# A change to a kernel

A Trainium2 kernel in raw Bass. Each change is traced through the code before it is run; then its result is given, and at the end why.

## The inputs

The reference program's inputs, by name, type and shape:

~~~text
x: float32 [16, 128, 256]
ctx_1024: float32 [16, 128, 256]
L0_xattn_Wq: float32 [256, 256]
L0_xattn_bq: float32 [256]
L0_xattn_Wk: float32 [256, 256]
L0_xattn_bk: float32 [256]
L0_xattn_Wv: float32 [256, 256]
L0_xattn_bv: float32 [256]
L0_xattn_Wo: float32 [256, 256]
L0_xattn_bo: float32 [256]
L0_ffn_wr: float32 [256, 8]
L0_ffn_br: float32 [8]
L0_ffn_w1: float32 [8, 256, 1024]
L0_ffn_b1: float32 [8, 1024]
L0_ffn_w2: float32 [8, 1024, 256]
L0_ffn_b2: float32 [8, 256]
~~~

## The kernel

This version passes the check below. Parts that the changes do not touch are left out, as marked.

~~~python
from contextlib import ExitStack
import concourse.bass as bass
from concourse import mybir
ALU = mybir.AluOpType
ACT = mybir.ActivationFunctionType
AX_X = mybir.AxisListType.X
F32 = mybir.dt.float32
F16 = mybir.dt.float16
BF16 = mybir.dt.bfloat16
I32 = mybir.dt.int32
class Batch:
    def __init__(self, half, parity):
        self.half, self.p, self.n = half, parity, half * 2 + parity
def cross_attention_moe_kernel(nc, x, ctxT, wqT, bqT, wkT, bkT, wvT, bv, woT, bo, wr, br, w1, b1T, w2, b2, out):
    NB, S, D = x.shape
    P = 128
    KC = D // P
    HEADS = 16
    HD = D // HEADS
    HG = P // HD
    QUAD = 4
    NQ = HEADS // QUAD
    E, _, F = w1.shape
    FC = F // P
    NTOK = NB * S
    TILES = NTOK // P
    SLOTS = (NTOK + E * (P - 1)) // P
    SLOTS_W = SLOTS + SLOTS % 2
    EPS = 1e-5
    SCALE = float(HD) ** -0.5
    NEWTON_STEPS = 3
    NEWTON_OPS = 3 + 3 * NEWTON_STEPS
    RSQRT_MAGIC = 0x5F3759DF
    OUT_OF_BOUNDS = 2 * NTOK
    PARTS = 3
    PRODUCTS = PARTS * (PARTS + 1) // 2
    SR = PRODUCTS * HD
    SCAN = (NB - 1).bit_length()
    assert S == P and D == KC * P and E * TILES == P
    with ExitStack() as ctx:
        def sb(name, shape, dt=F32):
            return ctx.enter_context(nc.sbuf_tensor(name, shape, dt))
        def psum(name, shape, dt=F32):
            return ctx.enter_context(nc.psum_tensor(name, shape, dt))
        def sem(name):
            return ctx.enter_context(nc.semaphore(name))
# ... lines 47 to 60 left out
        before = sb("before", [P, P], F16)
# ... lines 62 to 76 left out
        kT = sb("kT", [P, KC, P])
        q_parts = sb("q_parts", [P, PARTS, KC * P], BF16)
        k_parts = sb("k_parts", [P, PARTS, KC * P], BF16)
        stacks = sb("stacks", [P, 2, HG, KC, P], BF16)
        q_stack, k_stack = stacks[:, 0], stacks[:, 1]
# ... lines 82 to 111 left out
        PAD = E
# ... lines 113 to 131 left out
        s_idx = sb("s_idx", [P, 2, 1], I32)
        spare = v_diag[:].rearrange("p b c h s -> p (b c h s)")
        gathered = spare[:, 0:4 * D].rearrange("p (b d) -> p b d", b=2)
        xeT = spare[:, 4 * D:6 * D].rearrange("p (b c s) -> p b c s", b=2, c=KC)
        hT = spare[:, 6 * D:6 * D + F].rearrange("p (c s) -> p c s", c=FC)
        h_sb = probsT[:].rearrange("p b k -> p (b k)")
        y_sb = record[:, 0].rearrange("p (b d) -> p b d", b=2)
        x1_b2 = record[:, 1].rearrange("p (b d) -> p b d", b=2)
        b2_sb = stacks[:].rearrange("p o h c s -> p (o h c s)").bitcast(F32)[:, 0:E * D]
        banks = [psum(f"bank{i}", [P, 512]) for i in range(8)]
        S_BANK, O_BANK, T_BANK = banks[0:3], banks[3], banks[4:6]
        Y_BANK = banks[2:4]
        BANK_A, BANK_B = banks[6], banks[7]
        records = nc.dram_tensor("records", [NTOK, 2 * D], F32).ap()
        q_turn, k_turn = (nc.dram_tensor(n, [PARTS * HD, HG * KC * P], BF16).ap() for n in ("q_turn", "k_turn"))
        names = """consts_pool consts_dve wq_in wk_in wv_in wo_in wr_in bias_in w1_in w2_in b2_in
            xb_done k_split q_split k_parted q_parted k_turned q_turned k_stacked q_stacked k_ready v_ready v_taken xT_ready xT_taken q_ready q_taken
            stats1 aggr1 stats2 aggr2 newton xn_done xn2_done scores_ready max_done neg_done exp_done
            probsT_ready probsT_taken values_weighed recip_done recip_d_done rT_ready rT_taken oT_done
            y_ready x1_done x2T_ready x2T_taken logits_ready logits_taken
            onehot_done rank_ready seen_done code_done hot_done total_ready table ids_T_ready ids_T_done
            ids_ready ids_taken index_done slots_done
            idx_copied scattered xeT_ready xeT_taken h_ready h_taken hT_ready gelu_done ye_ready ye_done
            b2_done""".split()
        sm = {n: sem(n) for n in names}
        x_in = [sem("x_in0"), sem("x_in1")]
        ctx_in = [sem("ctx_in0"), sem("ctx_in1")]
        record_out = [sem("record_out0"), sem("record_out1")]
        gathered_in = [sem("gathered_in0"), sem("gathered_in1")]
        y_out = [sem("y_out0"), sem("y_out1")]
        STACKED = 16 * PARTS
        def held(eng, value):
            return value if isinstance(value, int) else eng.to_reg(value)
        def steps(eng, first, step, last):
            first()
            step(Batch(0, 0), Batch(0, 1), Batch(1, 0), None)
            with eng.Fori(0, NB // 2 - 2) as j:
                step(Batch(j, 1), Batch(j + 1, 0), Batch(j + 1, 1), Batch(j, 0))
                step(Batch(j + 1, 0), Batch(j + 1, 1), Batch(j + 2, 0), Batch(j, 1))
            h = NB // 2 - 1
            step(Batch(h - 1, 1), Batch(h, 0), Batch(h, 1), Batch(h - 1, 0))
            step(Batch(h, 0), Batch(h, 1), None, Batch(h - 1, 1))
            step(Batch(h, 1), None, None, Batch(h, 0))
            last(Batch(h, 1))
        def slots(eng, body):
            assert SLOTS % 2 == 1
            body(0, 0, 0)
            with eng.Fori(0, SLOTS // 2) as j:
                body(j * 2 + 1, 1, j)
                body(j * 2 + 2, 0, j + 1)
        block = ctx.enter_context(nc.Block())
        @block.sync
        def _(sp):
            def load(b):
                sp.dma_start(ctx_sb[:, b.p], ctxT[bass.ds(b.n, 1)].rearrange("o (c p) s -> p (o c) s", p=P)).then_inc(ctx_in[b.p], 16)
                sp.dma_start(x_sb[:, b.p], x[bass.ds(b.n, 1)].rearrange("o p d -> p (o d)")).then_inc(x_in[b.p], 16)
            def turn_parts(b, parts, turned, split, parted, turn):
                out = turned.rearrange("(t d) (h f) -> t h d f", t=PARTS, h=HG)
                for i in range(PARTS):
                    if i == 0:
                        sp.wait_ge(sm[split], b.n + 1)
                    else:
                        sp.wait_ge(sm[parted], b.n * PARTS + (i + 1))
                    sp.dma_start(out[i], parts[:, i]).then_inc(sm[turn], 16)
            def stack(b, dst, turned, turn, stacked, is_q):
                done, scored = held(sp, (b.n + 1) * STACKED), held(sp, b.n * NQ)
                sp.wait_ge(sm[turn], done)
                if not (isinstance(b.n, int) and b.n == 0):
                    sp.wait_ge(sm["scores_ready"], scored)
                row = 0
                for i in range(PARTS):
                    n = (PARTS - i) * HD
                    if is_q:
                        src = turned.rearrange("(t d) f -> t d f", t=PARTS)[i:i + 1].broadcast_to([PARTS - i, HD, HG * KC * P])
                    else:
                        src = turned[0:n]
                    sp.dma_start(dst[row:row + n].rearrange("p h c s -> p (h c s)"), src).then_inc(sm[stacked], 16)
                    row += n
            def make_stacks(b):
                turn_parts(b, q_parts, q_turn, "q_split", "q_parted", "q_turned")
                turn_parts(b, k_parts, k_turn, "k_split", "k_parted", "k_turned")
                stack(b, q_stack, q_turn, "q_turned", "q_stacked", True)
                stack(b, k_stack, k_turn, "k_turned", "k_stacked", False)
            def save_record(b):
                sp.wait_ge(sm["xn2_done"], b.n + 1)
                sp.dma_start(records[bass.ds(b.n * P, P), :], record[:, b.p]).then_inc(record_out[b.p], 16)
            def first():
                for b, names in ((Batch(0, 0), (("wk_in", wk_sb, wkT), ("wv_in", wv_sb, wvT), ("wq_in", wq_sb, wqT))),
                                 (Batch(0, 1), (("wo_in", wo_sb, woT),))):
                    load(b)
                    for name, dst, src in names:
                        sp.dma_start(dst[:], src.rearrange("(c p) n -> p c n", p=P)).then_inc(sm[name], 16)
                sp.dma_start(wr_sb[:], wr.rearrange("(c p) e -> p c e", p=P)).then_inc(sm["wr_in"], 16)
                make_stacks(Batch(0, 0))
            def step(b, nxt, after, prev):
                if after is not None:
                    sp.wait_ge(sm["v_ready"], b.n + 1)
                    sp.wait_ge(sm["xn_done"], b.n + 1)
                    sp.wait_ge(sm["xb_done"], b.n + 1)
                    load(after)
                if nxt is not None:
                    make_stacks(nxt)
                if prev is not None:
                    save_record(prev)
            def last(b):
                save_record(b)
                sp.dma_start(b2_sb, b2.rearrange("(o n) -> o n", o=1).broadcast_to([P, E * D])).then_inc(sm["b2_in"], 16)
            steps(sp, first, step, last)
        @block.gpsimd
        def _(pool):
            g = nc.gpsimd
            g.memset(v_diag[:], 0.0)
            g.memset(ident[:], 0.0)
            g.memset(before[:], 1.0)
            g.memset(ends[:], 0.0)
            g.memset(seen[:], 0.0).then_inc(sm["consts_pool"], 1)
            pool.wait_ge(sm["consts_pool"], 1)
            g.affine_select(out=ident[:], in_=ident[:], compare_op=ALU.not_equal, fill=1.0, base=0,
                            pattern=[[-1, P]], channel_multiplier=1)
            g.affine_select(out=before[:], in_=before[:], compare_op=ALU.is_ge, fill=0.0, base=-1,
                            pattern=[[1, P]], channel_multiplier=-1)
            g.memset(ones[:], 1.0)
            g.iota(iota_i[:], pattern=[[1, P]], base=0, channel_multiplier=0)
            g.iota(iota_part_i[:], pattern=[[1, 1]], base=0, channel_multiplier=1)
            g.iota(rev_i[:], pattern=[[-1, E]], base=E, channel_multiplier=0)
            g.iota(tok_i[:], pattern=[[P, NB]], base=1, channel_multiplier=1)
            g.iota(slot_i[:], pattern=[[1, SLOTS_W]], base=0, channel_multiplier=0).then_inc(sm["consts_pool"], 1)
            pool.wait_ge(sm["consts_pool"], 2)
            g.tensor_copy(iota_row[:], iota_i[:])
            g.tensor_copy(iota_part[:], iota_part_i[:])
            g.tensor_copy(rev[:], rev_i[:])
            g.tensor_copy(tok1[:], tok_i[:])
            g.tensor_copy(slot_f[:], slot_i[:]).then_inc(sm["consts_pool"], 1)
            def add_bo(b, used):
                pool.wait_ge(x_in[b.p], (b.half + 1) * 16)
                if used is not None:
                    pool.wait_ge(sm["x1_done"], used.n + 1)
                g.tensor_tensor(xb_sb[:, b.p], x_sb[:, b.p], bo_sb[:], ALU.add).then_inc(sm["xb_done"], 1)
            def split(b, whole, parts, split, parted):
                flat = whole[:].rearrange("p c s -> p (c s)")
                pool.wait_ge(sm[split], b.n + 1)
                g.tensor_tensor(flat, flat, parts[:, 0], ALU.subtract).then_inc(sm[parted], 1)
                rest = held(pool, b.n * PARTS + 1)
                pool.wait_ge(sm["consts_pool"], 3)
                pool.wait_ge(sm[parted], rest)
                g.tensor_copy(parts[:, 1], flat).then_inc(sm[parted], 1)
                pool.wait_ge(sm[parted], b.n * PARTS + 2)
                g.tensor_tensor(parts[:, 2], flat, parts[:, 1], ALU.subtract).then_inc(sm[parted], 1)
            def first():
                b = Batch(0, 0)
                pool.wait_ge(sm["bias_in"], 16 * 6)
                split(b, kT, k_parts, "k_split", "k_parted")
                split(b, qT, q_parts, "q_split", "q_parted")
                add_bo(b, None)
            def step(b, nxt, after, prev):
                if nxt is not None:
                    split(nxt, qT, q_parts, "q_split", "q_parted")
                    split(nxt, kT, k_parts, "k_split", "k_parted")
                    add_bo(nxt, prev)
            steps(pool, first, step, lambda b: None)
            def scatter(s, p, j):
                if not (isinstance(j, int) and j == 0):
                    pool.wait_ge(y_out[p], j * 16)
                g.tensor_copy(s_idx[:, p], scatter_i[:, bass.ds(s, 1)]).then_inc(sm["scattered"], 1)
                count = held(pool, s + 1)
                pool.wait_ge(sm["index_done"], 2)
                pool.wait_ge(sm["scattered"], count)
                pool.wait_ge(sm["ye_done"], count)
                g.indirect_dma_start(out=out[:, :], out_offset=bass.IndirectOffsetOnAxis(ap=s_idx[:, p], axis=0),
                                     in_=y_sb[:, p], in_offset=None, bounds_check=NTOK - 1, oob_is_err=False)\
                    .then_inc(y_out[p], 16)
            def gather(s, p, wait_used=True):
                if wait_used:
                    pool.wait_ge(sm["b2_done"], s - 1)
                    pool.wait_ge(sm["xeT_taken"], s - 1)
                g.tensor_copy(g_idx[:, p], gather_i[:, bass.ds(s, 1)]).then_inc(sm["idx_copied"], 1)
                copied = held(pool, s + 1)
                pool.wait_ge(sm["index_done"], 2)
                pool.wait_ge(sm["idx_copied"], copied)
                g.indirect_dma_start(out=gathered[:, p], out_offset=None, in_=records[:, :],
                                     in_offset=bass.IndirectOffsetOnAxis(ap=g_idx[:, p], axis=0))\
                    .then_inc(gathered_in[p], 16)
# ... lines 314 to 335 left out
        def _(act):
            a = nc.scalar
            def rep(v, n):
                return v.rearrange("(o n) -> o n", o=1).broadcast_to([P, n])
            act.dma_start(bk_sb[:], bkT).then_inc(sm["bias_in"], 16)
            act.dma_start(bq_sb[:], bqT).then_inc(sm["bias_in"], 16)
            act.dma_start(bv_sb[:], rep(bv, D)).then_inc(sm["bias_in"], 16)
            act.dma_start(bo_sb[:], rep(bo, D)).then_inc(sm["bias_in"], 16)
            act.dma_start(br_sb[:], rep(br, E)).then_inc(sm["bias_in"], 16)
            act.dma_start(b1_sb[:], b1T).then_inc(sm["bias_in"], 16)
            def load_expert(b):
                e = bass.ds(b.half, 1)
                if b.p == 0:
                    act.dma_start(w1_sb[:, e].rearrange("p o c f -> p (o c) f"),
                                  w1[e].rearrange("o (c p) f -> p (o c) f", p=P)).then_inc(sm["w1_in"], 16)
                else:
                    act.dma_start(w2_sb[:, e].rearrange("p o c d -> p (o c) d"),
                                  w2[e].rearrange("o (c p) d -> p (o c) d", p=P)).then_inc(sm["w2_in"], 16)
            def exps(b, q):
                act.wait_ge(sm["neg_done"], b.n * NQ + (q + 1))
                for i in range(QUAD):
                    h = QUAD * q + i
                    ins = a.activation(probs[:, h], S_BANK[q % 3][:, P * i:P * (i + 1)], ACT.Exp, scale=SCALE,
                                       bias=neg_max[:, h:h + 1], accum_out=sums[:, b.p, h:h + 1])
                ins.then_inc(sm["exp_done"], 1)
            def take_split(b, ready, turned, split, bank, bias, whole, parts):
                act.wait_ge(sm[ready], b.n + 1)
                if not (isinstance(b.n, int) and b.n == 0):
                    act.wait_ge(sm[turned], b.n * STACKED)
                for c in range(KC):
                    a.activation(parts[:, 0, P * c:P * (c + 1)], bank[:, P * c:P * (c + 1)], ACT.Identity,
                                 bias=bias[:, c:c + 1])
                for c in range(KC):
                    ins = a.activation(whole[:, c], bank[:, P * c:P * (c + 1)], ACT.Identity, bias=bias[:, c:c + 1])
                ins.then_inc(sm[split], 1)
            def take_k(b):
                take_split(b, "k_ready", "k_turned", "k_split", BANK_B, bk_sb, kT, k_parts)
            def take_q(b):
                take_split(b, "q_ready", "q_turned", "q_split", BANK_A, bq_sb, qT, q_parts)
            def take_xT(b):
                act.wait_ge(sm["xT_ready"], b.n + 1)
                a.copy(xnT[:], BANK_A[:, 0:D].rearrange("p (c s) -> p c s", c=KC)).then_inc(sm["xT_taken"], 1)
            def take_x2T(b):
                act.wait_ge(sm["x2T_ready"], b.n + 1)
                a.copy(x2T[:], BANK_B[:, 0:D].rearrange("p (c s) -> p c s", c=KC)).then_inc(sm["x2T_taken"], 1)
            def take_probsT(b, q):
                act.wait_ge(sm["probsT_ready"], b.n * NQ + (q + 1))
                if q >= 2:
                    act.wait_ge(sm["values_weighed"], b.n * NQ + (q - 1))
                elif not (isinstance(b.n, int) and b.n == 0):
                    act.wait_ge(sm["values_weighed"], b.n * NQ + (q - 1))
                a.copy(probsT[:, q % 2], T_BANK[q % 2][:]).then_inc(sm["probsT_taken"], 1)
            def take_rT(b):
                act.wait_ge(sm["rT_ready"], b.n + 1)
                a.copy(recipsT[:], O_BANK[:, D:2 * D].rearrange("p (c s) -> p c s", c=KC)).then_inc(sm["rT_taken"], 1)
            def first():
                act.wait_ge(sm["bias_in"], 16 * 6)
                take_k(Batch(0, 0))
                take_xT(Batch(0, 0))
                take_q(Batch(0, 0))
            def step(b, nxt, after, prev):
                load_expert(b)
                if nxt is not None:
                    take_xT(nxt)
                exps(b, 0)
                if nxt is not None:
                    take_q(nxt)
                exps(b, 1)
                if nxt is not None:
                    take_k(nxt)
                exps(b, 2)
                take_probsT(b, 0)
                exps(b, NQ - 1)
                take_probsT(b, 1)
                take_probsT(b, 2)
                if prev is not None:
                    take_x2T(prev)
                take_probsT(b, 3)
                take_rT(b)
            def last(b):
                take_x2T(b)
            steps(act, first, step, last)
            with nc.scalar.register("slot_expert_act") as reg:
                def expert_gelu(s, p, j):
                    a.reg_load(reg, slot_e_i[0:1, bass.ds(s, 1)])
                    e = nc.s_assert_within(a.snap(reg), 0, E - 1)
                    for c in range(FC):
                        if c % 4 == 0:
                            act.wait_ge(sm["hT_ready"], s * 2 + (c // 4 + 1))
                        ins = a.activation(hT[:, c], T_BANK[c // 4][:, P * (c % 4):P * (c % 4 + 1)], ACT.Gelu,
                                           bias=b1_sb[:, bass.ds(e * FC + c, 1)])
                        if c % 4 == 3:
                            ins.then_inc(sm["gelu_done"], 1)
                act.wait_ge(sm["slots_done"], 1)
                slots(act, expert_gelu)
        @block.vector
        def _(dve):
            v = nc.vector
            LN2, LN1 = 0, 1
            def stats_of(src, col, name, count):
                count = held(dve, count)
                v.bn_stats(stats[:, col], src).then_inc(sm["stats" + name], 1)
                dve.wait_ge(sm["consts_dve"], 1)
                dve.wait_ge(sm["stats" + name], count)
                v.bn_aggr(mean_var[:, col], stats[:, col]).then_inc(sm["aggr" + name], 1)
            def stats_x(b):
                dve.wait_ge(x_in[b.p], (b.half + 1) * 16)
                if not isinstance(b.n, int) or b.n > 0:
                    dve.wait_ge(sm["xn_done"], b.n)
                stats_of(x_sb[:, b.p], LN1, "1", b.n + 1)
            def inverse_roots(turn):
                n = [0]
                def link(ins):
                    n[0] += 1
                    ins.then_inc(sm["newton"], 1)
                    dve.wait_ge(sm["newton"], turn * NEWTON_OPS + n[0])
                link(v.tensor_scalar(nw_v[:], mean_var[:, :, 1], EPS, None, ALU.add))
                link(v.tensor_scalar(nw_i[:], nw_v[:].bitcast(I32), 1, None, ALU.logical_shift_right))
                link(v.tensor_scalar(nw_y[:].bitcast(I32), nw_i[:], -1, RSQRT_MAGIC, ALU.mult, ALU.add))
                for _ in range(NEWTON_STEPS):
                    link(v.tensor_tensor(nw_t[:], nw_y[:], nw_y[:], ALU.mult))
                    link(v.scalar_tensor_tensor(out=nw_u[:], in0=nw_t[:], scalar=-0.5, in1=nw_v[:],
                                                op0=ALU.mult, op1=ALU.mult))
                    link(v.scalar_tensor_tensor(out=nw_y[:], in0=nw_u[:], scalar=1.5, in1=nw_y[:],
                                                op0=ALU.add, op1=ALU.mult))
            def normalize(dst, src, col, done):
                v.tensor_scalar(dst, src, mean_var[:, col, 0:1], nw_y[:, col:col + 1],
                                ALU.subtract, ALU.mult).then_inc(done, 1)
            def maxima(b, q):
                dve.wait_ge(sm["scores_ready"], b.n * NQ + (q + 1))
                hs = slice(QUAD * q, QUAD * (q + 1))
                v.tensor_reduce(row_max[:, hs], S_BANK[q % 3][:].rearrange("p (h k) -> p h k", k=P), AX_X,
                                ALU.max).then_inc(sm["max_done"], 1)
                dve.wait_ge(sm["max_done"], b.n * NQ + (q + 1))
                v.tensor_scalar(neg_max[:, hs], row_max[:, hs], -SCALE, None, ALU.mult).then_inc(sm["neg_done"], 1)
            def residual(b):
                dve.wait_ge(sm["y_ready"], b.n + 1)
                dve.wait_ge(sm["xb_done"], b.n + 1)
                if not isinstance(b.n, int) or b.n >= 2:
                    dve.wait_ge(record_out[b.p], b.half * 16)
                v.tensor_tensor(record[:, b.p, 0:D], BANK_A[:, 0:D], xb_sb[:, b.p], ALU.add)\
                    .then_inc(sm["x1_done"], 1)
                dve.wait_ge(sm["x1_done"], b.n + 1)
                stats_of(record[:, b.p, 0:D], LN2, "2", b.n + 1)
            def take_v(b):
                dve.wait_ge(sm["v_ready"], b.n + 1)
                for c in range(KC):
                    blocks = v_diag[:, b.p, c].rearrange("p h (i d) -> p (h i) d", d=HD)[:, ::HG + 1, :]
                    ins = v.tensor_tensor(blocks, BANK_B[:, P * c:P * (c + 1)].rearrange("p (h d) -> p h d", d=HD),
                                          bv_sb[:, P * c:P * (c + 1)].rearrange("p (h d) -> p h d", d=HD), ALU.add)
                ins.then_inc(sm["v_taken"], 1)
            def take_logits(b):
                dve.wait_ge(sm["logits_ready"], b.n + 1)
                v.tensor_tensor(logits[:, bass.ds(b.n, 1)].rearrange("p o e -> p (o e)"), BANK_A[:, 0:E], br_sb[:],
                                ALU.add).then_inc(sm["logits_taken"], 1)
            def reciprocals(b):
                dve.wait_ge(sm["exp_done"], (b.n + 1) * NQ)
                v.reciprocal(recips[:], sums[:, b.p]).then_inc(sm["recip_done"], 1)
                dve.wait_ge(sm["recip_done"], b.n + 1)
                v.tensor_copy(recips_d[:], recips[:].unsqueeze(2).broadcast_to([P, HEADS, HD]))\
                    .then_inc(sm["recip_d_done"], 1)
            def normalize_heads(b):
                dve.wait_ge(sm["rT_taken"], b.n + 1)
                dve.wait_ge(sm["values_weighed"], (b.n + 1) * NQ)
                v.tensor_tensor(oT[:, b.p], O_BANK[:, 0:D].rearrange("p (c s) -> p c s", c=KC), recipsT[:],
                                ALU.mult).then_inc(sm["oT_done"], 1)
            def first():
                v.memset(mean_var[:], 1.0).then_inc(sm["consts_dve"], 1)
                dve.wait_ge(sm["consts_dve"], 1)
                dve.wait_ge(sm["consts_pool"], 3)
                dve.wait_ge(sm["bias_in"], 16 * 6)
                b = Batch(0, 0)
                stats_x(b)
                dve.wait_ge(sm["aggr1"], 1)
                inverse_roots(0)
                normalize(xn[:], x_sb[:, 0], LN1, sm["xn_done"])
                take_v(b)
                stats_x(Batch(0, 1))
                dve.wait_ge(sm["aggr1"], 2)
                inverse_roots(1)
                dve.wait_ge(sm["xT_ready"], 1)
                normalize(xn[:], x_sb[:, 1], LN1, sm["xn_done"])
            def step(b, nxt, after, prev):
                for q in range(NQ - 1):
                    maxima(b, q)
                if prev is not None:
                    residual(prev)
                maxima(b, NQ - 1)
                if after is not None:
                    stats_x(after)
                    dve.wait_ge(sm["aggr1"], after.n + 1)
                if prev is not None:
                    dve.wait_ge(sm["aggr2"], prev.n + 1)
                inverse_roots(b.n + 2)
                if after is not None:
                    dve.wait_ge(sm["xT_ready"], b.n + 2)
                    normalize(xn[:], x_sb[:, after.p], LN1, sm["xn_done"])
                if nxt is not None:
                    take_v(nxt)
                if prev is not None:
                    normalize(record[:, prev.p, D:2 * D], record[:, prev.p, 0:D], LN2, sm["xn2_done"])
                reciprocals(b)
                if prev is not None:
                    take_logits(prev)
                normalize_heads(b)
            def last(b):
                residual(b)
                dve.wait_ge(sm["aggr2"], b.n + 1)
                inverse_roots(b.n + 3)
                normalize(record[:, b.p, D:2 * D], record[:, b.p, 0:D], LN2, sm["xn2_done"])
                take_logits(b)
            steps(dve, first, step, last)
            n = [0]
            def link(ins):
                n[0] += 1
                ins.then_inc(sm["table"], 1)
                dve.wait_ge(sm["table"], n[0])
            by_expert, by_place = [P, NB, E], [P, NB, P]
            dve.wait_ge(sm["logits_taken"], NB)
            link(v.tensor_reduce(best[:], logits[:], AX_X, ALU.max))
            link(v.tensor_tensor(keyed[:], logits[:], best[:].unsqueeze(2).broadcast_to(by_expert), ALU.is_equal))
# ... lines 557 to 562 left out
            for k in range(SCAN):
# ... lines 564 to 566 left out
                if k == SCAN - 1:
                    v.tensor_copy(seen[:, (k + 1) % 2, 1:1 + d], seen[:, k % 2, 1:1 + d]).then_inc(sm["seen_done"], 1)
                else:
                    link(v.tensor_copy(seen[:, (k + 1) % 2, 1:1 + d], seen[:, k % 2, 1:1 + d]))
            link(v.tensor_scalar(e_code[:], key[:], -float(TILES), float(E * TILES), ALU.mult, ALU.add))
# ... lines 572 to 612 left out
            with nc.vector.register("slot_expert_dve") as reg:
                def take_xe(s, p):
                    dve.wait_ge(sm["xeT_ready"], s + 1)
                    v.tensor_copy(xeT[:, p], BANK_A[:, 0:D].rearrange("p (c s) -> p c s", c=KC))\
                        .then_inc(sm["xeT_taken"], 1)
                def take_h(s):
                    for c in range(2):
                        dve.wait_ge(sm["h_ready"], s * 2 + (c + 1))
                        v.tensor_copy(h_sb[:, 512 * c:512 * (c + 1)], S_BANK[c][:]).then_inc(sm["h_taken"], 1)
                def add_b2(s, p, j):
                    v.reg_load(reg, slot_e_i[0:1, bass.ds(s, 1)])
                    e = nc.s_assert_within(v.snap(reg), 0, E - 1)
                    dve.wait_ge(gathered_in[p], (j + 1) * 16)
                    v.tensor_tensor(x1_b2[:, p], gathered[:, p, 0:D], b2_sb[:, bass.ds(e * D, D)], ALU.add)\
                        .then_inc(sm["b2_done"], 1)
                def finish(s, p, j):
                    dve.wait_ge(sm["b2_done"], s + 1)
                    dve.wait_ge(sm["ye_ready"], s + 1)
                    if not (isinstance(j, int) and j == 0):
                        dve.wait_ge(y_out[p], j * 16)
                    v.tensor_tensor(y_sb[:, p], x1_b2[:, p], Y_BANK[p][:, 0:D], ALU.add)\
                        .then_inc(sm["ye_done"], 1)
                def turn(s, p, j, more=True):
                    take_h(s + 1)
                    finish(s, p, j)
                    if more:
                        take_xe(s + 2, p)
                        dve.wait_ge(sm["ye_done"], s + 1)
                        add_b2(s + 2, p, j + 1)
# ... lines 642 to 645 left out
                take_h(0)
                turn(0, 0, 0)
                turn(1, 1, 0)
                with dve.Fori(1, SLOTS // 2 - 1) as j:
                    turn(j * 2, 0, j)
                    turn(j * 2 + 1, 1, j)
                j = SLOTS // 2 - 1
                turn(j * 2, 0, j)
                turn(j * 2 + 1, 1, j, False)
                finish(SLOTS - 1, 0, j + 1)
        @block.tensor
        def _(pe):
            t = nc.tensor
            def project_k(b):
                pe.wait_ge(ctx_in[b.p], (b.half + 1) * 16)
                for m in range(KC):
                    for c in range(KC):
                        ins = t.matmul(BANK_B[:, P * m:P * (m + 1)], wk_sb[:, c, P * m:P * (m + 1)], ctx_sb[:, b.p, c],
                                       start=(c == 0), stop=(c == KC - 1))
                ins.then_inc(sm["k_ready"], 1)
            def project_v(b):
                for c in range(KC):
                    ins = t.matmul(BANK_B[:, 0:D], ctx_sb[:, b.p, c], wv_sb[:, c], start=(c == 0), stop=(c == KC - 1))
                ins.then_inc(sm["v_ready"], 1)
            def turn_x(b):
                pe.wait_ge(sm["xn_done"], b.n + 1)
                for c in range(KC):
                    ins = t.transpose(BANK_A[:, P * c:P * (c + 1)], xn[:, P * c:P * (c + 1)], ident[:])
                ins.then_inc(sm["xT_ready"], 1)
            def project_q(b):
                pe.wait_ge(sm["xT_taken"], b.n + 1)
                for m in range(KC):
                    for c in range(KC):
                        ins = t.matmul(BANK_A[:, P * m:P * (m + 1)], wq_sb[:, c, P * m:P * (m + 1)], xnT[:, c],
                                       start=(c == 0), stop=(c == KC - 1))
                ins.then_inc(sm["q_ready"], 1)
            def scores(b, qs, first):
                if qs[0] == 0:
                    pe.wait_ge(sm["q_stacked"], (b.n + 1) * STACKED)
                    pe.wait_ge(sm["k_stacked"], (b.n + 1) * STACKED)
                for q in qs:
                    if q == NQ - 1:
                        pe.wait_ge(sm["exp_done"], b.n * NQ + 1)
                    elif q == 0 and not first:
                        pe.wait_ge(sm["exp_done"], b.n * NQ)
                    for i in range(QUAD):
                        c, h = divmod(q * QUAD + i, HG)
                        ins = t.matmul(S_BANK[q % 3][:, P * i:P * (i + 1)], q_stack[0:SR, h, c], k_stack[0:SR, h, c],
                                       start=True, stop=True)
                    ins.then_inc(sm["scores_ready"], 1)
            def project_o(b):
                pe.wait_ge(sm["oT_done"], b.n + 1)
                for c in range(KC):
                    ins = t.matmul(BANK_A[:, 0:D], oT[:, b.p, c], wo_sb[:, c], start=(c == 0), stop=(c == KC - 1))
                ins.then_inc(sm["y_ready"], 1)
            def turn_x2(b):
                pe.wait_ge(sm["xn2_done"], b.n + 1)
                for c in range(KC):
                    ins = t.transpose(BANK_B[:, P * c:P * (c + 1)], record[:, b.p, D + P * c:D + P * (c + 1)], ident[:])
                ins.then_inc(sm["x2T_ready"], 1)
            def route(b):
                pe.wait_ge(sm["x2T_taken"], b.n + 1)
                for c in range(KC):
                    ins = t.matmul(BANK_A[:, 0:E], x2T[:, c], wr_sb[:, c], start=(c == 0), stop=(c == KC - 1))
                ins.then_inc(sm["logits_ready"], 1)
            def turn_probs(b, q):
                pe.wait_ge(sm["exp_done"], b.n * NQ + (q + 1))
                if not (isinstance(b.n, int) and b.n == 0 and q < 2):
                    pe.wait_ge(sm["probsT_taken"], b.n * NQ + q - 1)
                for i in range(QUAD):
                    ins = t.transpose(T_BANK[q % 2][:, P * i:P * (i + 1)], probs[:, QUAD * q + i], ident[:])
                ins.then_inc(sm["probsT_ready"], 1)
            def weigh_values(b, q):
                pe.wait_ge(sm["probsT_taken"], b.n * NQ + (q + 1))
                for i in range(QUAD):
                    c, h = divmod(q * QUAD + i, HG)
                    ins = t.matmul(O_BANK[:, P * c:P * (c + 1)], v_diag[:, b.p, c, h], probsT[:, q % 2, P * i:P * (i + 1)],
                                   start=(h == 0), stop=(h == HG - 1))
                ins.then_inc(sm["values_weighed"], 1)
            def turn_recips(b):
                pe.wait_ge(sm["recip_d_done"], b.n + 1)
                flat = recips_d[:].rearrange("p h d -> p (h d)")
                for c in range(KC):
                    ins = t.transpose(O_BANK[:, D + P * c:D + P * (c + 1)], flat[:, P * c:P * (c + 1)], ident[:])
                ins.then_inc(sm["rT_ready"], 1)
            def first():
                b = Batch(0, 0)
                pe.wait_ge(sm["consts_pool"], 3)
                pe.wait_ge(sm["wk_in"], 16)
                project_k(b)
                turn_x(b)
                pe.wait_ge(sm["wv_in"], 16)
                pe.wait_ge(sm["k_split"], 1)
                project_v(b)
                pe.wait_ge(sm["wq_in"], 16)
                project_q(b)
                pe.wait_ge(sm["wo_in"], 16)
                pe.wait_ge(sm["wr_in"], 16)
            def step(b, nxt, after, prev):
                if nxt is not None:
                    if isinstance(b.n, int) and b.n < 2:
                        pe.wait_ge(sm["q_split"], b.n + 1)
                    else:
                        pe.wait_ge(sm["logits_taken"], b.n - 1)
                    turn_x(nxt)
                scores(b, range(NQ - 1), prev is None)
                if nxt is not None:
                    if isinstance(b.n, int) and b.n < 2:
                        pe.wait_ge(sm["v_taken"], b.n + 1)
                    else:
                        pe.wait_ge(sm["x2T_taken"], b.n - 1)
                    project_k(nxt)
                    project_q(nxt)
                scores(b, [NQ - 1], prev is None)
                turn_probs(b, 0)
                if prev is not None:
                    if nxt is not None:
                        pe.wait_ge(sm["q_split"], nxt.n + 1)
                    else:
                        pe.wait_ge(sm["logits_taken"], b.n - 1)
                    project_o(prev)
                turn_probs(b, 1)
                pe.wait_ge(sm["v_taken"], b.n + 1)
                if nxt is not None:
                    pe.wait_ge(sm["k_split"], nxt.n + 1)
                    project_v(nxt)
                weigh_values(b, 0)
                turn_probs(b, 2)
                weigh_values(b, 1)
                if prev is not None:
                    if nxt is not None:
                        pe.wait_ge(sm["v_taken"], nxt.n + 1)
                    else:
                        pe.wait_ge(sm["x2T_taken"], b.n - 1)
                    turn_x2(prev)
                turn_probs(b, 3)
                weigh_values(b, 2)
                if prev is not None:
                    pe.wait_ge(sm["x1_done"], b.n)
                    route(prev)
                weigh_values(b, 3)
                turn_recips(b)
            def last(b):
                pe.wait_ge(sm["logits_taken"], b.n)
                project_o(b)
                pe.wait_ge(sm["x2T_taken"], b.n)
                turn_x2(b)
                pe.wait_ge(sm["x1_done"], b.n + 1)
                route(b)
            steps(pe, first, step, last)
            pe.wait_ge(sm["onehot_done"], 1)
            t.matmul(BANK_B[:, 0:NB * E], before[:], onehot[:].rearrange("p b e -> p (b e)"), start=True, stop=False)
            pe.wait_ge(sm["seen_done"], 1)
            pe.wait_ge(sm["table"], 4 + 2 * SCAN)
            t.matmul(BANK_B[:, 0:NB * E], ones[:], seen[:, SCAN % 2, 0:NB].rearrange("p b e -> p (b e)"),
                     start=False, stop=True).then_inc(sm["rank_ready"], 1)
            t.matmul(BANK_A[:, 0:E], ones[:], seen[:, SCAN % 2, NB], start=True, stop=True).then_inc(sm["total_ready"], 1)
            for b in range(NB):
                pe.wait_ge(sm["hot_done"], 2 * b + 2)
                ins = t.matmul(BANK_B[:, 0:P], code_tok[:, b], place_hot[:, b], start=(b == 0), stop=(b == NB - 1))
            ins.then_inc(sm["ids_T_ready"], 1)
            pe.wait_ge(sm["ids_T_done"], 1)
            pe.wait_ge(sm["code_done"], 1)
            t.matmul(BANK_A[:, 0:SLOTS_W], ids_T[:], code_hot[:], start=True, stop=True).then_inc(sm["ids_ready"], 1)
            pe.wait_ge(sm["w1_in"], 16 * E)
            pe.wait_ge(sm["w2_in"], 16 * E)
            pe.wait_ge(sm["ids_taken"], 1)
            pe.wait_ge(sm["slots_done"], 1)
            def turn_xe(s, p, j):
                pe.wait_ge(gathered_in[p], (j + 1) * 16)
                if not (isinstance(s, int) and s == 0):
                    pe.wait_ge(sm["xeT_taken"], s)
                for c in range(KC):
                    ins = t.transpose(BANK_A[:, P * c:P * (c + 1)], gathered[:, p, D + P * c:D + P * (c + 1)], ident[:])
                ins.then_inc(sm["xeT_ready"], 1)
            def up(s, p, e):
                pe.wait_ge(sm["xeT_taken"], s + 1)
                for n in range(2):
                    for c in range(KC):
                        ins = t.matmul(S_BANK[n][:], xeT[:, p, c],
                                       w1_flat[:, bass.ds(e * (KC * F) + (c * F + 512 * n), 512)],
                                       start=(c == 0), stop=(c == KC - 1))
                    ins.then_inc(sm["h_ready"], 1)
            def turn_h(s):
                for c in range(FC):
                    if c % 4 == 0:
                        pe.wait_ge(sm["h_taken"], s * 2 + (c // 4 + 1))
                    ins = t.transpose(T_BANK[c // 4][:, P * (c % 4):P * (c % 4 + 1)], h_sb[:, P * c:P * (c + 1)],
                                      ident[:])
                    if c % 4 == 3:
                        ins.then_inc(sm["hT_ready"], 1)
            def down(s, p, e):
                for c in range(FC):
                    if c % 4 == 0:
                        pe.wait_ge(sm["gelu_done"], s * 2 + (c // 4 + 1))
                    ins = t.matmul(Y_BANK[p][:, 0:D], hT[:, c],
                                   w2_flat[:, bass.ds(e * (FC * D) + c * D, D)],
                                   start=(c == 0), stop=(c == FC - 1))
                ins.then_inc(sm["ye_ready"], 1)
# ... lines 845 to 847 left out
                def expert_of(reg, s):
                    t.reg_load(reg, slot_e_i[0:1, bass.ds(s, 1)])
                    return nc.s_assert_within(t.snap(reg), 0, E - 1)
# ... lines 851 to 874 left out
def kernel(x, ctx_1024, L0_xattn_Wq, L0_xattn_bq, L0_xattn_Wk, L0_xattn_bk, L0_xattn_Wv, L0_xattn_bv, L0_xattn_Wo,
# ... lines 876 to 880 left out
    E, F = np.asarray(L0_ffn_b1).shape
# ... lines 882 to 894 left out
    args = [nc.dram_tensor(f"in_{k}", v.shape, F32, kind="ExternalInput").ap() for k, v in arrays.items()]
    out = nc.dram_tensor("out", [x.shape[0] * x.shape[1], x.shape[2]], F32, kind="ExternalOutput").ap()
# ... lines 897 to 900 left out
~~~

## The check

Each version is built for the chip and then run in the instruction-level simulator with its race detector on. The run must end, and the outputs must be finite and agree with the reference within bounds. A version can fail by a data race, a semaphore race, a deadlock, NaN or inf, wrong values, a read of memory that it has not written, or a refusal by the build. The simulator fills memory that was never written with NaN and refuses most reads of bytes that still belong to an earlier tile.

## Change 1, to the kernel above

~~~diff
--- before.py
+++ after.py
@@ -390,19 +390,14 @@
                 a.copy(recipsT[:], O_BANK[:, D:2 * D].rearrange("p (c s) -> p c s", c=KC)).then_inc(sm["rT_taken"], 1)
             def first():
                 act.wait_ge(sm["bias_in"], 16 * 6)
-                take_k(Batch(0, 0))
-                take_xT(Batch(0, 0))
-                take_q(Batch(0, 0))
+                for b in (Batch(0, 0), Batch(0, 1)):
+                    take_k(b)
+                    take_xT(b)
+                    take_q(b)
             def step(b, nxt, after, prev):
                 load_expert(b)
-                if nxt is not None:
-                    take_xT(nxt)
                 exps(b, 0)
-                if nxt is not None:
-                    take_q(nxt)
                 exps(b, 1)
-                if nxt is not None:
-                    take_k(nxt)
                 exps(b, 2)
                 take_probsT(b, 0)
                 exps(b, NQ - 1)
@@ -411,7 +406,12 @@
                 if prev is not None:
                     take_x2T(prev)
                 take_probsT(b, 3)
+                if after is not None:
+                    take_xT(after)
+                    take_k(after)
                 take_rT(b)
+                if after is not None:
+                    take_q(after)
             def last(b):
                 take_x2T(b)
             steps(act, first, step, last)
@@ -739,36 +739,28 @@
                 project_v(b)
                 pe.wait_ge(sm["wq_in"], 16)
                 project_q(b)
+                nxt = Batch(0, 1)
+                pe.wait_ge(sm["v_taken"], 1)
+                project_k(nxt)
+                pe.wait_ge(sm["q_split"], 1)
+                turn_x(nxt)
+                project_q(nxt)
                 pe.wait_ge(sm["wo_in"], 16)
                 pe.wait_ge(sm["wr_in"], 16)
             def step(b, nxt, after, prev):
-                if nxt is not None:
-                    if isinstance(b.n, int) and b.n < 2:
-                        pe.wait_ge(sm["q_split"], b.n + 1)
-                    else:
-                        pe.wait_ge(sm["logits_taken"], b.n - 1)
-                    turn_x(nxt)
                 scores(b, range(NQ - 1), prev is None)
-                if nxt is not None:
-                    if isinstance(b.n, int) and b.n < 2:
-                        pe.wait_ge(sm["v_taken"], b.n + 1)
-                    else:
-                        pe.wait_ge(sm["x2T_taken"], b.n - 1)
-                    project_k(nxt)
-                    project_q(nxt)
-                scores(b, [NQ - 1], prev is None)
-                turn_probs(b, 0)
                 if prev is not None:
                     if nxt is not None:
                         pe.wait_ge(sm["q_split"], nxt.n + 1)
                     else:
                         pe.wait_ge(sm["logits_taken"], b.n - 1)
                     project_o(prev)
-                turn_probs(b, 1)
-                pe.wait_ge(sm["v_taken"], b.n + 1)
+                scores(b, [NQ - 1], prev is None)
+                turn_probs(b, 0)
                 if nxt is not None:
                     pe.wait_ge(sm["k_split"], nxt.n + 1)
                     project_v(nxt)
+                turn_probs(b, 1)
                 weigh_values(b, 0)
                 turn_probs(b, 2)
                 weigh_values(b, 1)
@@ -783,8 +775,20 @@
                 if prev is not None:
                     pe.wait_ge(sm["x1_done"], b.n)
                     route(prev)
+                if after is not None:
+                    if prev is not None:
+                        pe.wait_ge(sm["logits_taken"], b.n)
+                        turn_x(after)
+                        pe.wait_ge(sm["x2T_taken"], b.n)
+                    else:
+                        pe.wait_ge(sm["q_split"], nxt.n + 1)
+                        turn_x(after)
+                        pe.wait_ge(sm["v_taken"], nxt.n + 1)
+                    project_k(after)
                 weigh_values(b, 3)
                 turn_recips(b)
+                if after is not None:
+                    project_q(after)
             def last(b):
                 pe.wait_ge(sm["logits_taken"], b.n)
                 project_o(b)
~~~

### Trace

1. The hunks, in the diff's order.
   - ACT `first`: runs `take_k`, `take_xT`, `take_q` for batches 0 and 1 (BANK_A, BANK_B, kT, qT, k_parts, q_parts, xnT; k_split, q_split, xT_taken).
   - ACT `step`: drops the three takes for `nxt`. It adds `take_xT(after)` and `take_k(after)` after `take_probsT(b, 3)`, and `take_q(after)` after `take_rT(b)`.
   - PE `first`: adds `project_k(1)`, `turn_x(1)`, `project_q(1)`, behind v_taken 1 and q_split 1.
   - PE `step`: removes the nxt projections and their waits. It moves `project_o(prev)` before the last scores and `project_v(nxt)` before `turn_probs(b, 1)`, and removes `pe.wait_ge(sm["v_taken"], b.n + 1)`.
   - PE `step` end: adds `turn_x(after)`, `project_k(after)` and `project_q(after)`, with waits on logits_taken, x2T_taken, q_split and v_taken.

2. BANK_B in `first`. The order is k(0), `k_split` 1, v(0), `v_taken` 1, k(1). ACT's `take_k(1)` waits `k_ready` 2. PE then does not write BANK_B until `project_v(1)` in step 0, which waits `k_split` with nxt.n+1 = 2. Each write follows the evacuation before it, so the bank is clean here.

3. BANK_A in `first`. The order is turn_x(0), `xT_taken` 1, q(0), `q_split` 1, turn_x(1), `xT_taken` 2, q(1). `take_xT(1)` rewrites xnT, last read by `project_q(0)`. ACT has passed `q_ready` 1 in `take_q(0)` by then, so the matmuls reading xnT are complete. This one closes on that wait.

4. BANK_A in a middle step, b = 5. q(6) was projected at the end of step 4. `project_o(4)` waits `q_split` 7, which is q(6) taken. `route(4)` waits `x1_done` 5, so y(4) has been added. `turn_x(7)` waits `logits_taken` 5, which is batch 4's logits. `project_q(7)` waits `xT_taken` 8. In step 0 there is no prev, and `turn_x(2)` waits `q_split` 2. In the last step nxt is None and `project_o` waits `logits_taken` b-1, the route of the step before. All are ordered.

5. BANK_B, b = 5. k(6) is there from step 4. `project_v(6)` waits `k_split` 7, `turn_x2(4)` waits `v_taken` 7, and `project_k(7)` waits `x2T_taken` 5, the copy of batch 4. Step 0 uses `v_taken` 2 instead. No overwrite of live data appears.

6. Does the removed `v_taken` b.n+1 wait leave `weigh_values` reading v_diag too early? For b = 0, `first` waits `v_taken` 1. For b = 1, step 0 waits `v_taken` nxt.n+1 = 2 in its after branch. For later b, the previous step waits the same count before `turn_x2`. PE takes its waits in program order, so v_diag is filled before it is read.

7. Can the new order deadlock? ACT's `take_k(1)` needs `k_turned` 48, which comes from SP's `make_stacks(0)`. That needs only the splits of batch 0 and Pool's parts. Pool in step 0 waits `q_split` 2 and then `k_split` 2; ACT raises them in the other order, and neither waits for Pool's batch 1 parts. `take_k(2)` in ACT step 0 needs `k_turned` 96, from SP's `make_stacks(1)`, whose turns precede its `scores_ready` waits. `turn_x(2)` needs `xn_done` 3; DVE step 0 needs only `xT_ready` 2 and the load of batch 2, and SP issues that after `v_ready` 1. In step 5, DVE's `residual(4)` stands before `maxima(5, 3)`, and PE issues `project_o(4)` before the last scores. No cycle is found.

8. kT, k_parts, qT and q_parts. `take_split` for batch 1 waits the turned semaphore at 1·STACKED = 48. Those 48 come from DMAs of all three parts, and the third follows Pool's last subtract (`parted` 3). So the rewritten SBUF buffers are free: the completed DMAs have read the parts, and Pool has finished with the whole.

9. The DRAM buffers are next. `turn_parts` writes q_turn and k_turn: `sp.dma_start(out[i], parts[:, i])`. `stack` reads them: `sp.dma_start(dst[row:row + n]..., src).then_inc(sm[stacked], 16)`. There is one q_turn and one k_turn, not a pair by parity. What orders batch 1's write after batch 0's stack reads? SP waits `sp.wait_ge(sm[split], b.n + 1)`, here `q_split` 2, before the i = 0 write. SP never waits q_stacked or k_stacked.

10. In the old code `q_split` 2 did imply it. `project_q(1)` and `project_k(1)` came after `scores(0, range(3))`, which starts with `pe.wait_ge(sm["q_stacked"], (b.n + 1) * STACKED)` and the same for k_stacked. So the ready count, then ACT's split, then SP's write all followed the completed stack reads.

11. In the new code, follow `q_split` 2 back. ACT's `take_q(1)` needs `q_ready` 2 and `q_turned` 48. `q_ready` 2 needs `xT_taken` 2, `xn_done` 2, `q_split` 1 and `v_taken` 1, all in `first`. `q_turned` 48 says only that batch 0's writes into q_turn landed; the stack reads are issued after that same count. SP's other waits in step 0 are `v_ready` 1, `xn_done` 1 and `xb_done` 1, none downstream of q_stacked. PE's first q_stacked wait is in `scores(0, ...)`, after both projections of batch 1.

12. Does the shared SP queue order them? The Trainium skill's page on DMA: Bandwidth & Descriptors says that nothing orders DMAs across the 16 engines and that the completion semaphore is the ordering an author has. The write `out[i]` splits its rows differently from the stack read, which spans up to 48 rows, or a broadcast for q. The bytes overlap: batch 0's i = 0 stack of q reads the first HD rows, exactly what batch 1's i = 0 turn writes. The pair is unordered.

13. k_turn is alike. `k_split` 2 follows `take_k(1)`, which needs `k_ready` 2 (behind `v_taken` 1) and `k_turned` 48, never `k_stacked` 48. The k stack reads `turned[0:n]` for n = 3·HD, 2·HD and HD, which meet batch 1's three writes.

14. A middle trip, b = 5: SP step 5 writes q_turn for batch 6 after `q_split` 7. That comes from `project_q(6)` at the end of PE step 4, whose scores waited only for batch 4's stack. Batch 5's stack reads, issued in SP step 4, are waited for by PE in step 5. The gap recurs in every such trip.

15. Do the stacks themselves collide? `stack(1)` waits `scores_ready` 4, so q_stack and k_stack of batch 0 have been read, and the stacked increments of batch 1 follow PE's wait at 48. That also keeps the q_stacked waits unambiguous. The omitted lines show no SP wait, since SP's block is printed whole.

16. Weighing: banks, v_diag and the wait cycles hold up. The fault is that pulling the projections ahead of `scores` removed the only order between the stack reads and the next batch's writes of q_turn and k_turn. The missing order is there on every schedule, while wrong values would depend on timing. The forecast is a data race in DRAM, first on q_turn between batch 0's stack reads and batch 1's turn.

Verdict before the run: it fails with a data race (chance of passing: 8 in 100).

### Result

The version failed with a data race.

~~~text
RaceCondition: Single-core race (core 0)
WRITE(q_turn) without proper synchronization with prior op READ(q_turn) that updates q_stacked to 16, but this WRITE only waited on q_stacked >= 0. Both are SDMA packets (numbered per (queue, engine) ring, over the whole run, in the order their producers registered them): prior is packets on HWDGE queue of SP (qSPDynamicHW) engines 0,1,2 (#15 on engine 0); current is packets on HWDGE queue of SP (qSPDynamicHW) engines 0,1,2,3,4,5,6,7 (#23 on engine 0): the two DMAs spray these bytes over their engines differently (or the simulator does not know which engine moves which byte of one of them, as  [cut]
Prior Instruction I-74 :  SP DMACopy wait:S[q_turned]>=48 out=[dt.bfloat16@stacks_set:[[4096, 48], [1, 1], [1, 2048]]] in=[dt.bfloat16@q_turn_set:[[0, 3], [2048, 16], [1, 2048]]] queue=qSPDynamicHW mode=Copy oob_is_err=True cce_op=AluOpType.bypass single_packet=False ant_dge_precooked=False  update:S[q_stacked]+=16
Current Instruction I-87 :  SP DMACopy wait:S[q_split]>=2 out=[dt.bfloat16@q_turn_set:[[256, 8], [2048, 16], [1, 256]]] in=[dt.bfloat16@q_parts_set:[[768, 128], [1, 1], [1, 256]]] queue=qSPDynamicHW mode=Copy oob_is_err=True cce_op=AluOpType.bypass single_packet=False ant_dge_precooked=False  update:S[q_turned]+=16
~~~

## Trying a fix

Steps 9 to 14 found this. I-74 is batch 0's i = 0 stack read (three copies, `q_stacked` to 16); I-87 is batch 1's first turn write behind `q_split` 2. The repair tried here makes SP wait for both stacked counts, `b.n * STACKED`, before rewriting `q_turn` or `k_turn`.

~~~diff
--- before.py
+++ after.py
@@ -209,4 +209,7 @@
                     row += n
             def make_stacks(b):
+                if not (isinstance(b.n, int) and b.n == 0):
+                    sp.wait_ge(sm["q_stacked"], b.n * STACKED)
+                    sp.wait_ge(sm["k_stacked"], b.n * STACKED)
                 turn_parts(b, q_parts, q_turn, "q_split", "q_parted", "q_turned")
                 turn_parts(b, k_parts, k_turn, "k_split", "k_parted", "k_turned")
~~~

Batch b's turn writes now follow all 3·b completed stack reads per buffer; all were issued earlier by SP, waiting only for `scores_ready` (b-1)·NQ, so no wait cycle appears. The count is exact, because batch b's own stacked increments come later in SP's program. The early projections stay. The remaining risk is a second fault that this race hid in the moved bank or expert-loop waits, though a recount of BANK_A, BANK_B and xnT finds none. Chance of passing: 88 in 100.

The patched version passed the check.

The pass confirms that the two waits close the `q_turn` race and that no second fault showed; the patched version was not run on a chip. It is a cure: the first wait covers `q_turn`, the second `k_turn`. Their placement also holds the `q_turn` writes for `k_stacked`, more order than needed, giving up that overlap. The forecast's "waiting only for `scores_ready`" is false: `stack` also has `sp.wait_ge(sm[turn], done)`. Its mention of expert-loop waits does not apply either: change 1 moved none. No wait was tested alone.

## Why change 1 failed

In the passing kernel the order came through `scores(b, range(NQ - 1), ...)`, which waits for both stacked counts before `project_k(nxt)` and `project_q(nxt)` can lead to a split.

The deciding rule is on the Trainium skill's DMA page: nothing orders DMAs across the 16 engines, and the completion semaphore is the available order. Within one ring a later packet's write does come after an earlier packet's read, but the message puts the read on engines 0 to 2 and the write on engines 0 to 7, so ring order does not cover the pair. A chip is therefore exposed too: an overwrite could reach rows not yet read (not run).

The trace in hindsight. The forecast was right, by the right cause. Steps 9 to 12 decided it.

Step 7 is false where it says "DVE step 0 needs only `xT_ready` 2 and the load of batch 2". Four `maxima` calls come first, so `scores_ready` 4 is needed as well. PE issues those scores earlier in step 0, so its finding of no cycle stands. Step 11's list of SP's other waits in step 0 holds only up to the first write of `q_turn`: later in that step `stack` waits for `scores_ready` 4, which does follow `q_stacked` 48 but comes after the write, so the conclusion stands.

The patched version's pass settles, for the simulator, the doubts on banks, `v_diag` and deadlock in steps 2 to 7. It also has a wait for the `k_turn` gap of step 13, which no message named. The steps that decided the case rested on no left-out lines.

To carry over. When a projection is moved ahead of the consumer whose wait it used to follow, list what that wait also protected: here the DRAM staging buffers, one for q and one for k, whose reading DMAs nothing else ordered before the next batch's write.
